# A change to a kernel

A Trainium2 kernel in Tile for eight cores. Each change is traced through the code before it is run; then its result is given, and at the end why.

## The inputs

From the reference program:

~~~python
kernel_name = 'mk_seq_postln_d1_jaxref_r4_a4bc7a'
~~~

The reference program's inputs, by name, type and shape, before any split over the cores:

~~~text
L0_attn_x: bfloat16 [8, 2048, 256]
L0_attn_W_in: bfloat16 [256, 1024]
L0_attn_conv_w: bfloat16 [512, 1, 4]
L0_attn_conv_b: bfloat16 [512]
L0_attn_W_xproj: bfloat16 [512, 33]
L0_attn_A_log: bfloat16 [512, 16]
L0_attn_D: bfloat16 [512]
L0_attn_W_out: bfloat16 [512, 256]
L0_ffn_w_gate: bfloat16 [704, 256]
L0_ffn_w_up: bfloat16 [704, 256]
L0_ffn_w_down: bfloat16 [256, 704]
~~~

## The kernel

This version passes the check below.

~~~python
import concourse.bass as bass
import concourse.tile as tile
from concourse import mybir
from concourse.masks import make_identity
ACTF = mybir.ActivationFunctionType
ALU = mybir.AluOpType
AX = mybir.AxisListType
BF = mybir.dt.bfloat16
F32 = mybir.dt.float32
F16 = mybir.dt.float16
U16 = mybir.dt.uint16
NT = 16
DI = 512
I = 704
PE_CONV = (2, 3)
FPAY = 352 + 192
def input_shard_spec():
    c = ("core_a", "core_b", "hbm")
    return {
        "L0_attn_x": (c, None, None),
        "L0_ffn_w_gate": (c, None),
        "L0_ffn_w_up": (c, None),
        "L0_ffn_w_down": (c, None),
    }
def kernel(tc, ins, outs):
    nc = tc.nc
    out = outs[0]
    x = ins["L0_attn_x"]
    groups = [list(range(8))]
    with (
        tc.sbuf_pool(name="const", bufs=1) as cp,
        tc.sbuf_pool(name="work", bufs=2) as wp,
        tc.psum_pool(name="psA", bufs=4) as psA,
        tc.psum_pool(name="psG", bufs=2) as psG,
    ):
        x_sb = cp.tile([128, NT, 256], BF, name="x_sb")
        xv = x[0].rearrange("(n p) d -> p n d", p=128)
        for q in range(4):
            eng = nc.sync if q % 2 == 0 else nc.scalar
            eng.dma_start(out=x_sb[:, q * 4:(q + 1) * 4, :], in_=xv[:, q * 4:(q + 1) * 4, :])
        win = cp.tile([128, 2, 1024], BF, name="win")
        nc.scalar.dma_start(out=win[:], in_=ins["L0_attn_W_in"].rearrange("(k p) n -> p k n", p=128))
        cw = cp.tile([128, 4, 4], BF, name="cw")
        nc.gpsimd.dma_start(out=cw[:], in_=ins["L0_attn_conv_w"].rearrange("(a p) o j -> p a (o j)", p=128))
        cbD = cp.tile([128, 2, 4], BF, name="cbD")
        nc.gpsimd.dma_start(out=cbD[:, 0, :], in_=ins["L0_attn_conv_b"].rearrange("(a p) -> p a", p=128))
        nc.gpsimd.dma_start(out=cbD[:, 1, :], in_=ins["L0_attn_D"].rearrange("(a p) -> p a", p=128))
        wgu = cp.tile([88, 2, 256], BF, name="wgu")
        nc.sync.dma_start(out=wgu[:, 0, :], in_=ins["L0_ffn_w_gate"][:, :])
        nc.sync.dma_start(out=wgu[:, 1, :], in_=ins["L0_ffn_w_up"][:, :])
        wdn = cp.tile([32, 704], BF, name="wdn")
        nc.sync.dma_start(out=wdn[:], in_=ins["L0_ffn_w_down"][:, :])
        wx = cp.tile([128, 4, 33], BF, name="wx")
        nc.gpsimd.dma_start(out=wx[:], in_=ins["L0_attn_W_xproj"].rearrange("(a p) n -> p a n", p=128))
        wout = cp.tile([128, 4, 256], BF, name="wout")
        nc.sync.dma_start(out=wout[:], in_=ins["L0_attn_W_out"].rearrange("(a p) n -> p a n", p=128))
        ident = cp.tile([128, 128], BF, name="ident")
        make_identity(nc, ident[:])
        mhalf = cp.tile([128, 4], F32, name="mhalf")
        nc.gpsimd.memset(mhalf[:], -0.5)
        cwf = cp.tile([128, 4, 4], F32, name="cwf")
        nc.vector.tensor_copy(cwf[:], cw[:])
        cbDf = cp.tile([128, 2, 4], F32, name="cbDf")
        nc.vector.tensor_copy(cbDf[:], cbD[:])
        warm = psG.tile([128, 1024], F32, name="warm", tag="g")
        for _ in range(24):
            nc.tensor.matmul(warm[:, :128], lhsT=ident[:], rhs=ident[:], start=True, stop=True)
        dgc = cp.tile([128, 4, 4, 128], BF, name="dgc")
        dgD = cp.tile([128, 4, 128], BF, name="dgD")
        for a in range(4):
            for j in range(4 if a in PE_CONV else 0):
                nc.gpsimd.tensor_scalar(dgc[:, a, j, :], ident[:], cwf[:, a, j:j + 1], None, op0=ALU.mult)
            nc.gpsimd.tensor_scalar(dgD[:, a, :], ident[:], cbDf[:, 1, a:a + 1], None, op0=ALU.mult)
        xT = cp.tile([128, 2, 2048], BF, name="xT")
        for c in range(4):
            p = psA.tile([128, 2, 512], BF, name="pxT", tag="a")
            for k in range(2):
                for u in range(4):
                    nc.tensor.transpose(p[:, k, u * 128:(u + 1) * 128],
                                        x_sb[:, c * 4 + u, k * 128:(k + 1) * 128], ident[:])
            nc.vector.tensor_copy(xT[:, :, c * 512:(c + 1) * 512], p[:])
        def quant_rows(src, P, nb, dst, tag):
            am = wp.tile([P, nb], F32, name="am" + tag)
            nc.vector.tensor_reduce(am[:], src, axis=AX.X, op=ALU.max, apply_absolute_value=True)
            sc = wp.tile([P, nb], F32, name="sc" + tag)
            nc.vector.tensor_scalar(sc[:], am[:], 1.0 / 6.0, 1e-12, op0=ALU.mult, op1=ALU.max)
            rs = wp.tile([P, nb], F32, name="rs" + tag)
            nc.vector.tensor_scalar(rs[:], sc[:], 16384.0, None, op0=ALU.mult)
            s2 = wp.tile([P, nb], F32, name="s2" + tag)
            nc.vector.tensor_copy(s2[:], rs[:])
            nc.vector.reciprocal(rs[:], rs[:])
            q = wp.tile([P, nb, 16], F16, name="q" + tag)
            nc.vector.tensor_tensor(q[:], src, rs[:].unsqueeze(2).broadcast_to([P, nb, 16]), op=ALU.mult)
            qu = q[:].bitcast(U16)
            nc.vector.tensor_scalar(qu, qu, 255.0, None, op0=ALU.add)
            nc.vector.tensor_scalar(qu, qu, 0xFE00, None, op0=ALU.bitwise_and)
            nc.vector.tensor_tensor(dst, q[:], s2[:].unsqueeze(2).broadcast_to([P, nb, 16]), op=ALU.mult)
        wguq = cp.tile([88, 2, 16, 16], BF, name="wguq")
        for w in range(2):
            quant_rows(wgu[:, w, :].rearrange("p (b j) -> p b j", j=16), 88, 16,
                       wguq[:, w].rearrange("p j b -> p b j"), "g")
        wdnq = cp.tile([32, 16, 44], BF, name="wdnq")
        quant_rows(wdn[:].rearrange("p (b j) -> p b j", j=16), 32, 44,
                   wdnq[:].rearrange("p j b -> p b j"), "d")
        mine = cp.tile([128, FPAY], BF, name="mine")
        nc.vector.memset(mine[:], 0.0)
        pt = psA.tile([128, 1024], BF, name="pt", tag="a")
        wguf = wguq[:].rearrange("p w j b -> p w (j b)")
        wdnf = wdnq[:].rearrange("p j b -> p (j b)")
        for w in range(2):
            for k in range(2):
                o = (w * 2 + k) * 88
                nc.tensor.transpose(pt[:, o:o + 88], wguf[:, w, k * 128:(k + 1) * 128], ident[:88, :88])
        for kk in range(6):
            n = 128 if kk < 5 else 64
            o = 352 + kk * 32
            nc.tensor.transpose(pt[:n, o:o + 32], wdnf[:, kk * 128:kk * 128 + n], ident[:32, :32])
        nc.vector.tensor_copy(mine[:, :352 + 160], pt[:, :352 + 160])
        nc.vector.tensor_copy(mine[:64, 352 + 160:], pt[:64, 352 + 160:FPAY])
        wall = cp.tile([128, 8, FPAY], BF, name="wall")
        with tc.collective(replica_groups=groups, shared_outs=[wall[:]], sems=1, stream="w") as cc:
            (recv,) = cc.sems
            inc = cc.remote_dma_broadcast_einops(wall[:], mine[:], remote_sem=recv, repeat="R p f -> S p R f")
            cc.wait_inc(recv, inc, acquire=[wall[:]])
        xp = cp.tile([128, 4, 2056], BF, name="xp", tag="R0")
        xc = cp.tile([128, 4, 2048], BF, name="xc")
        sz = cp.tile([128, 4, 2048], BF, name="sz")
        xct = cp.tile([128, NT, 512], BF, name="xct", tag="R1")
        ssm = cp.tile([128, NT, 33], F32, name="ssm")
        nc.gpsimd.memset(xp[:, :, 0:3], 0.0)
        def inproj(col0, h):
            p = psG.tile([128, 1024], F32, name="pin", tag="g")
            for s in range(2):
                for k in range(2):
                    t0 = h * 1024 + s * 512
                    nc.tensor.matmul(p[:, s * 512:(s + 1) * 512], lhsT=win[:, k, col0:col0 + 128],
                                     rhs=xT[:, k, t0:t0 + 512], start=(k == 0), stop=(k == 1))
            return p
        def xproj(a, h):
            p = inproj(a * 128, h)
            nc.scalar.copy(xp[:, a, 3 + h * 1024:3 + (h + 1) * 1024], p[:])
        def conv_pe(a, h):
            p2 = psG.tile([128, 1024], F32, name="pcv", tag="g")
            for s in range(2):
                t0 = h * 1024 + s * 512
                for j in range(4):
                    nc.tensor.matmul(p2[:, s * 512:(s + 1) * 512], lhsT=dgc[:, a, j, :],
                                     rhs=xp[:, a, t0 + j:t0 + j + 512], start=(j == 0), stop=(j == 3))
            nc.scalar.activation(xc[:, a, h * 1024:(h + 1) * 1024], p2[:], ACTF.Silu, bias=cbDf[:, 0, a:a + 1])
        def conv_dve(a, h):
            t0 = h * 1024
            acc = wp.tile([128, 1024], BF, name="cacc")
            nc.vector.tensor_scalar(acc[:], xp[:, a, t0:t0 + 1024], cwf[:, a, 0:1], None, op0=ALU.mult)
            for j in range(1, 4):
                pr = wp.tile([128, 1024], BF, name="cpr")
                nc.vector.tensor_scalar(pr[:], xp[:, a, t0 + j:t0 + j + 1024], cwf[:, a, j:j + 1], None, op0=ALU.mult)
                nc.vector.tensor_tensor(acc[:], acc[:], pr[:], op=ALU.add)
            nc.scalar.activation(xc[:, a, t0:t0 + 1024], acc[:], ACTF.Silu, bias=cbDf[:, 0, a:a + 1])
        def ssm_half(h):
            pss = psA.tile([128, 8, 33], F32, name="pss", tag="a")
            for u in range(8):
                t = h * 8 + u
                for a in range(4):
                    nc.tensor.matmul(pss[:, u, :], lhsT=xc[:, a, t * 128:(t + 1) * 128], rhs=wx[:, a, :],
                                     start=(a == 0), stop=(a == 3))
            nc.vector.tensor_copy(ssm[:, h * 8:(h + 1) * 8, :], pss[:])
        def trans_half(h):
            for u2 in range(4):
                p = psA.tile([128, 2, 512], BF, name="pxc", tag="a")
                for v in range(2):
                    t = h * 8 + u2 * 2 + v
                    for a in range(4):
                        nc.tensor.transpose(p[:, v, a * 128:(a + 1) * 128], xc[:, a, t * 128:(t + 1) * 128], ident[:])
                t = h * 8 + u2 * 2
                nc.vector.tensor_copy(xct[:, t:t + 2, :], p[:])
        def zproj(a, h):
            p = inproj(512 + a * 128, h)
            nc.scalar.activation(sz[:, a, h * 1024:(h + 1) * 1024], p[:], ACTF.Silu)
        for h in range(2):
            for a in range(4):
                xproj(a, h)
                if a in PE_CONV:
                    conv_pe(a, h)
                else:
                    conv_dve(a, h)
            if h == 1:
                for a in range(4):
                    zproj(a, 0)
            ssm_half(h)
            trans_half(h)
        delta = cp.tile([128, NT], F32, name="delta")
        nc.scalar.activation(delta[:], ssm[:, :, 0], ACTF.Softplus)
        dB = cp.tile([128, NT, 16], BF, name="dB")
        nc.vector.scalar_tensor_tensor(dB[:], ssm[:, :, 1:17], 1.0 / 2048.0,
                                       delta[:].unsqueeze(2).broadcast_to([128, NT, 16]),
                                       op0=ALU.mult, op1=ALU.mult)
        Cb = cp.tile([128, NT, 16], BF, name="Cb")
        nc.gpsimd.tensor_copy(Cb[:], ssm[:, :, 17:33])
        CT = cp.tile([16, 2048], BF, name="CT")
        for c in range(2):
            p = psA.tile([16, 1024], BF, name="pCT", tag="a")
            for u in range(8):
                nc.tensor.transpose(p[:, u * 128:(u + 1) * 128], Cb[:, c * 8 + u, :], ident[:])
            nc.vector.tensor_copy(CT[:, c * 1024:(c + 1) * 1024], p[:])
        ph = psA.tile([16, 512], F32, name="ph", tag="a")
        for t in range(NT):
            nc.tensor.matmul(ph[:], lhsT=dB[:, t, :], rhs=xct[:, t, :], start=(t == 0), stop=(t == NT - 1))
        hT = cp.tile([16, 512], BF, name="hT")
        nc.vector.tensor_copy(hT[:], ph[:])
        for a in range(4):
            zproj(a, 1)
        def quant(src, nb, dst, tag):
            am = wp.tile([128, 2, nb], F32, name="qam" + tag)
            nc.vector.tensor_reduce(am[:], src.rearrange("p u j b -> p u b j"), axis=AX.X, op=ALU.max,
                                    apply_absolute_value=True)
            sb = wp.tile([128, 2, nb], BF, name="qsb" + tag)
            nc.vector.tensor_scalar(sb[:], am[:], 16384.0 / 6.0, 16384e-12, op0=ALU.mult, op1=ALU.max)
            rb = wp.tile([128, 2, nb], BF, name="qrb" + tag)
            with nc.allow_low_precision(reason="bf16 block scale"):
                nc.vector.reciprocal(rb[:], sb[:])
            q = wp.tile([128, 2, 16, nb], F16, name="qq" + tag)
            nc.vector.tensor_tensor(q[:], src, rb[:].unsqueeze(2).broadcast_to([128, 2, 16, nb]), op=ALU.mult)
            qu = q[:].bitcast(U16)
            nc.vector.tensor_scalar(qu, qu, 255.0, None, op0=ALU.add)
            nc.vector.tensor_scalar(qu, qu, 0xFE00, None, op0=ALU.bitwise_and)
            eng = nc.gpsimd if tag == "h" else nc.vector
            eng.tensor_tensor(dst, q[:], sb[:].unsqueeze(2).broadcast_to([128, 2, 16, nb]), op=ALU.mult)
        def rstd_of(mv, tag):
            ve = wp.tile([128, 2], F32, name="ve" + tag)
            nc.vector.tensor_scalar(ve[:], mv[:, :, 1], 1e-5, None, op0=ALU.add)
            rstd = wp.tile([128, 2], F32, name="rstd" + tag)
            nc.gpsimd.tensor_tensor(rstd[:], ve[:], mhalf[:, :2], op=ALU.pow)
            nmr = wp.tile([128, 2], F32, name="nmr" + tag)
            nc.vector.scalar_tensor_tensor(nmr[:], mv[:, :, 0], -1.0, rstd[:], op0=ALU.mult, op1=ALU.mult)
            return rstd, nmr
        x1s, x1qTs, hqs, obs = {}, {}, {}, {}
        def stage_a(pr):
            t0 = pr * 256
            g = wp.tile([128, 4, 256], BF, name="g")
            for a2 in range(2):
                p = psA.tile([128, 2, 256], F32, name="py", tag="a")
                for v in range(2):
                    a = a2 * 2 + v
                    nc.tensor.matmul(p[:, v, :], lhsT=hT[:, a * 128:(a + 1) * 128], rhs=CT[:, t0:t0 + 256],
                                     start=True, stop=False)
                    nc.tensor.matmul(p[:, v, :], lhsT=dgD[:, a, :], rhs=xc[:, a, t0:t0 + 256],
                                     start=False, stop=True)
                nc.vector.tensor_tensor(g[:, a2 * 2:a2 * 2 + 2, :], p[:], sz[:, a2 * 2:a2 * 2 + 2, t0:t0 + 256], op=ALU.mult)
            p = psA.tile([128, 2, 256], F32, name="pat", tag="a")
            mv = wp.tile([128, 2, 2], F32, name="mv1")
            for v in range(2):
                for a in range(4):
                    nc.tensor.matmul(p[:, v, :], lhsT=g[:, a, v * 128:(v + 1) * 128], rhs=wout[:, a, :],
                                     start=(a == 0), stop=False)
                for k in range(2):
                    nc.tensor.matmul(p[:, v, k * 128:(k + 1) * 128], lhsT=xT[:, k, t0 + v * 128:t0 + (v + 1) * 128],
                                     rhs=ident[:], start=False, stop=(k == 1))
                st = wp.tile([128, 6], F32, name="st1")
                nc.vector.bn_stats(st[:], p[:, v, :])
                nc.vector.bn_aggr(mv[:, v, :], st[:])
            rstd, nmr = rstd_of(mv, "1")
            x1 = wp.tile([128, 2, 16, 16], BF, name="x1", bufs=4)
            for v in range(2):
                nc.scalar.activation(x1[:, v].rearrange("p j b -> p b j"),
                                     p[:, v].rearrange("p (b j) -> p b j", j=16),
                                     ACTF.Identity, scale=rstd[:, v:v + 1], bias=nmr[:, v:v + 1])
            x1s[pr] = x1
            x1q = wp.tile([128, 2, 16, 16], BF, name="x1q")
            quant(x1[:], 16, x1q[:], "x")
            x1qT = wp.tile([128, 2, 256], BF, name="x1qT", bufs=3)
            x1qTs[pr] = x1qT
            p = psA.tile([128, 2, 256], BF, name="pxq", tag="a")
            x1qf = x1q[:].rearrange("p u j b -> p u (j b)")
            for k in range(2):
                for v in range(2):
                    nc.tensor.transpose(p[:, k, v * 128:(v + 1) * 128], x1qf[:, v, k * 128:(k + 1) * 128], ident[:])
            nc.scalar.copy(x1qT[:], p[:])
        def stage_b(pr):
            x1qT = x1qTs.pop(pr)
            hh = wp.tile([128, 2, 16, 44], BF, name="hh")
            for v in range(2):
                pg = psG.tile([128, 2, 512], F32, name="pg", tag="g")
                pu = psG.tile([128, 2, 512], F32, name="pu", tag="g")
                for w, pp in ((0, pg), (1, pu)):
                    for hf in range(2):
                        for k in range(2):
                            o = w * 176 + k * 88
                            nc.tensor.matmul(pp[:, hf, :352], lhsT=x1qT[:, k, v * 128:(v + 1) * 128],
                                             rhs=wall[:, hf * 4:hf * 4 + 4, o:o + 88],
                                             start=(k == 0), stop=(k == 1))
                sg = wp.tile([128, 2, 352], BF, name="sg")
                nc.scalar.activation(sg[:], pg[:, :, :352], ACTF.Silu)
                nc.vector.tensor_tensor(
                    hh[:, v].rearrange("p j (f b) -> p f b j", f=2),
                    pu[:, :, :352].rearrange("p f (b j) -> p f b j", j=16),
                    sg[:].rearrange("p f (b j) -> p f b j", j=16), op=ALU.mult)
            hq = wp.tile([128, 2, 16, 44], BF, name="hq")
            hqs[pr] = hq
            quant(hh[:], 44, hq[:], "h")
        def stage_c(pr):
            x1 = x1s.pop(pr)
            hqf = hqs.pop(pr)[:].rearrange("p u j b -> p u (j b)")
            if pr % 2 == 0:
                obs[pr // 2] = wp.tile([128, 4, 256], BF, name="ob")
            ob = obs[pr // 2]
            mv = wp.tile([128, 2, 2], F32, name="mv2")
            r2 = wp.tile([128, 2, 256], F32, name="r2")
            for v in range(2):
                p = psA.tile([128, 6, 128], BF, name="phq", tag="a")
                for kk in range(6):
                    n = 128 if kk < 5 else 64
                    nc.tensor.transpose(p[:n, kk, :], hqf[:, v, kk * 128:kk * 128 + n], ident[:])
                hqT = wp.tile([128, 6, 128], BF, name="hqT")
                nc.scalar.copy(hqT[:, :5, :], p[:, :5, :])
                nc.scalar.copy(hqT[:64, 5, :], p[:64, 5, :])
                pd = psA.tile([128, 256], F32, name="pd", tag="a")
                for kk in range(6):
                    n = 128 if kk < 5 else 64
                    nc.tensor.matmul(pd[:], lhsT=hqT[:n, kk, :],
                                     rhs=wall[:n, :, 352 + kk * 32:352 + kk * 32 + 32],
                                     start=(kk == 0), stop=(kk == 5))
                nc.vector.tensor_tensor(r2[:, v].rearrange("p (b j) -> p b j", j=16),
                                        pd[:].rearrange("p (b j) -> p b j", j=16),
                                        x1[:, v].rearrange("p j b -> p b j"), op=ALU.add)
                st = wp.tile([128, 6], F32, name="st2")
                nc.vector.bn_stats(st[:], r2[:, v, :])
                nc.vector.bn_aggr(mv[:, v, :], st[:])
            rstd, nmr = rstd_of(mv, "2")
            for v in range(2):
                nc.gpsimd.tensor_scalar(ob[:, (pr % 2) * 2 + v, :], r2[:, v, :], rstd[:, v:v + 1], nmr[:, v:v + 1],
                                        op0=ALU.mult, op1=ALU.add)
            if pr % 2 == 0:
                return
            c = pr // 2
            every = cp.tile([128, 8, 1024], BF, name=f"every{c}", tag=f"R{c % 2}")
            with tc.collective(replica_groups=groups, shared_outs=[every[:]], sems=1, stream="o") as cc:
                (recv,) = cc.sems
                inc = cc.remote_dma_broadcast_einops(every[:], ob[:].rearrange("p u f -> p (u f)"), remote_sem=recv,
                                                     repeat="R p f -> S p R f")
                cc.wait_inc(recv, inc, acquire=[every[:]])
            for r in range(8):
                nc.sync.dma_start(out=out[r, c * 512:(c + 1) * 512, :].rearrange("(u p) f -> p u f", p=128),
                                  in_=every[:, r, :].rearrange("p (u f) -> p u f", f=256))
        NP = NT // 2
        for s in range(NP + 3):
            if s < NP:
                stage_a(s)
            if 0 <= s - 1 < NP:
                stage_b(s - 1)
            if 0 <= s - 3 < NP:
                stage_c(s - 3)
~~~

## The check

Each version is built for the chip and then run in the instruction-level simulator with its race detector on. The run must end, and the outputs must be finite and agree with the reference within bounds. A version can fail by a data race, a semaphore race, a deadlock, NaN or inf, wrong values, a read of memory that it has not written, or a refusal by the build. The simulator fills memory that was never written with NaN and refuses most reads of bytes that still belong to an earlier tile. Tile gives a tile its slot at its first write; tiles of one tag take their slots in the order in which the code first writes them, while other ready work may be reordered; a deadlock over slots is found when the kernel is built. The race detector takes semaphore waits and drains, with what follows from them, as order. Queue order serves between TensorE's matmuls and transposes, except in the row-tile case below; on another engine it does not order a compute instruction's write after an earlier compute instruction's read, whatever the distance. It also counts as data races, when nothing orders them, two engines on one PSUM bank and 32-partition quadrant, reads included; two matmuls from different row tiles of one tiling mode into one bank and quadrant; and two Pool instructions in which different Q7 cores both read or both write the same 16 partitions, the cores being counted from each operand's start partition. A wait on an engine's compute instruction covers its earlier compute instructions. Most reads of SBUF or PSUM bytes last written under another tensor's name are refused, padding included.

## Change 1, to the kernel above

~~~diff
--- before.py
+++ after.py
@@ -13,6 +13,7 @@
 DI = 512
 I = 704
 PE_CONV = (2, 3)
+RND = 1.5 * 2.0 ** 32
 FPAY = 352 + 192
 def input_shard_spec():
     c = ("core_a", "core_b", "hbm")
@@ -99,29 +100,37 @@
         for w in range(2):
             quant_rows(wgu[:, w, :].rearrange("p (b j) -> p b j", j=16), 88, 16,
                        wguq[:, w].rearrange("p j b -> p b j"), "g")
-        wdnq = cp.tile([32, 16, 44], BF, name="wdnq")
+        wdnq = cp.tile([32, 768], BF, name="wdnq")
         quant_rows(wdn[:].rearrange("p (b j) -> p b j", j=16), 32, 44,
-                   wdnq[:].rearrange("p j b -> p b j"), "d")
+                   wdnq[:, :704].rearrange("p (j b) -> p b j", j=16), "d")
+        nc.vector.tensor_copy(wdnq[:, 704:], wdnq[:, 640:704])
         mine = cp.tile([128, FPAY], BF, name="mine")
-        nc.vector.memset(mine[:], 0.0)
         pt = psA.tile([128, 1024], BF, name="pt", tag="a")
         wguf = wguq[:].rearrange("p w j b -> p w (j b)")
-        wdnf = wdnq[:].rearrange("p j b -> p (j b)")
         for w in range(2):
             for k in range(2):
                 o = (w * 2 + k) * 88
                 nc.tensor.transpose(pt[:, o:o + 88], wguf[:, w, k * 128:(k + 1) * 128], ident[:88, :88])
         for kk in range(6):
-            n = 128 if kk < 5 else 64
             o = 352 + kk * 32
-            nc.tensor.transpose(pt[:n, o:o + 32], wdnf[:, kk * 128:kk * 128 + n], ident[:32, :32])
-        nc.vector.tensor_copy(mine[:, :352 + 160], pt[:, :352 + 160])
-        nc.vector.tensor_copy(mine[:64, 352 + 160:], pt[:64, 352 + 160:FPAY])
+            nc.tensor.transpose(pt[:, o:o + 32], wdnq[:, kk * 128:(kk + 1) * 128], ident[:32, :32])
+        nc.vector.tensor_copy(mine[:], pt[:, :FPAY])
         wall = cp.tile([128, 8, FPAY], BF, name="wall")
         with tc.collective(replica_groups=groups, shared_outs=[wall[:]], sems=1, stream="w") as cc:
             (recv,) = cc.sems
             inc = cc.remote_dma_broadcast_einops(wall[:], mine[:], remote_sem=recv, repeat="R p f -> S p R f")
             cc.wait_inc(recv, inc, acquire=[wall[:]])
+        wgp = cp.tile([128, 4, 16, 44], BF, name="wgp")
+        wgs = wall[:, :, :352].rearrange("p (q e) (m c) -> p q e m c", e=2, c=88)
+        wgd = wgp[:].rearrange("p m j (q b) -> p m q j b", q=4)
+        def regather():
+            for q in range(4):
+                ev, od = wgs[:, q, 0], wgs[:, q, 1]
+                d = wgd[:, :, q]
+                nc.gpsimd.tensor_copy(d[:, :, :, 0:5], ev[:, :, 0:80].rearrange("p m (b j) -> p m j b", j=16))
+                nc.gpsimd.tensor_copy(d[:, :, 0:8, 5], ev[:, :, 80:88])
+                nc.gpsimd.tensor_copy(d[:, :, 8:16, 5], od[:, :, 0:8])
+                nc.gpsimd.tensor_copy(d[:, :, :, 6:11], od[:, :, 8:88].rearrange("p m (b j) -> p m j b", j=16))
         xp = cp.tile([128, 4, 2056], BF, name="xp", tag="R0")
         xc = cp.tile([128, 4, 2048], BF, name="xc")
         sz = cp.tile([128, 4, 2048], BF, name="sz")
@@ -209,34 +218,51 @@
         nc.vector.tensor_copy(hT[:], ph[:])
         for a in range(4):
             zproj(a, 1)
-        def quant(src, nb, dst, tag):
+        regather()
+        S = {}
+        def scales(src, nb, tag, st):
             am = wp.tile([128, 2, nb], F32, name="qam" + tag)
             nc.vector.tensor_reduce(am[:], src.rearrange("p u j b -> p u b j"), axis=AX.X, op=ALU.max,
                                     apply_absolute_value=True)
-            sb = wp.tile([128, 2, nb], BF, name="qsb" + tag)
+            sb = wp.tile([128, 2, nb], BF, name="qsb" + tag, bufs=3)
             nc.vector.tensor_scalar(sb[:], am[:], 16384.0 / 6.0, 16384e-12, op0=ALU.mult, op1=ALU.max)
+            st["sb" + tag] = sb
+        def fp4(src, nb, tag, st):
+            sb = st["sb" + tag]
             rb = wp.tile([128, 2, nb], BF, name="qrb" + tag)
             with nc.allow_low_precision(reason="bf16 block scale"):
                 nc.vector.reciprocal(rb[:], sb[:])
-            q = wp.tile([128, 2, 16, nb], F16, name="qq" + tag)
+            q = wp.tile([128, 2, 16, nb], F16, name="qq" + tag, bufs=3)
             nc.vector.tensor_tensor(q[:], src, rb[:].unsqueeze(2).broadcast_to([128, 2, 16, nb]), op=ALU.mult)
             qu = q[:].bitcast(U16)
-            nc.vector.tensor_scalar(qu, qu, 255.0, None, op0=ALU.add)
-            nc.vector.tensor_scalar(qu, qu, 0xFE00, None, op0=ALU.bitwise_and)
-            eng = nc.gpsimd if tag == "h" else nc.vector
-            eng.tensor_tensor(dst, q[:], sb[:].unsqueeze(2).broadcast_to([128, 2, 16, nb]), op=ALU.mult)
-        def rstd_of(mv, tag):
+            nc.vector.tensor_scalar(qu, qu, RND, RND, op0=ALU.add, op1=ALU.subtract)
+            st["q" + tag] = q
+        def rescale(nb, tag, dst, st):
+            sb, q = st.pop("sb" + tag), st.pop("q" + tag)
+            nc.gpsimd.tensor_tensor(dst, q[:], sb[:].unsqueeze(2).broadcast_to([128, 2, 16, nb]), op=ALU.mult)
+        def stats(p, tag, st):
+            mv = wp.tile([128, 2, 2], F32, name="mv" + tag)
+            for v in range(2):
+                b6 = wp.tile([128, 6], F32, name="st" + tag)
+                nc.vector.bn_stats(b6[:], p[:, v, :])
+                nc.vector.bn_aggr(mv[:, v, :], b6[:])
             ve = wp.tile([128, 2], F32, name="ve" + tag)
             nc.vector.tensor_scalar(ve[:], mv[:, :, 1], 1e-5, None, op0=ALU.add)
             rstd = wp.tile([128, 2], F32, name="rstd" + tag)
             nc.gpsimd.tensor_tensor(rstd[:], ve[:], mhalf[:, :2], op=ALU.pow)
+            st["mv" + tag], st["rstd" + tag] = mv, rstd
+        def normalise(p, tag, dst, st):
+            mv, rstd = st.pop("mv" + tag), st.pop("rstd" + tag)
             nmr = wp.tile([128, 2], F32, name="nmr" + tag)
             nc.vector.scalar_tensor_tensor(nmr[:], mv[:, :, 0], -1.0, rstd[:], op0=ALU.mult, op1=ALU.mult)
-            return rstd, nmr
-        x1s, x1qTs, hqs, obs = {}, {}, {}, {}
-        def stage_a(pr):
+            for v in range(2):
+                o, i = dst(v), p[:, v]
+                if len(o.shape) == 3:
+                    i = i.rearrange("p (b j) -> p b j", j=16)
+                nc.scalar.activation(o, i, ACTF.Identity, scale=rstd[:, v:v + 1], bias=nmr[:, v:v + 1])
+        def y_mm(st, pr):
             t0 = pr * 256
-            g = wp.tile([128, 4, 256], BF, name="g")
+            st["py"] = []
             for a2 in range(2):
                 p = psA.tile([128, 2, 256], F32, name="py", tag="a")
                 for v in range(2):
@@ -245,90 +271,83 @@
                                      start=True, stop=False)
                     nc.tensor.matmul(p[:, v, :], lhsT=dgD[:, a, :], rhs=xc[:, a, t0:t0 + 256],
                                      start=False, stop=True)
+                st["py"].append(p)
+        def y_gate(st, pr):
+            t0 = pr * 256
+            g = wp.tile([128, 4, 256], BF, name="g")
+            for a2, p in enumerate(st.pop("py")):
                 nc.vector.tensor_tensor(g[:, a2 * 2:a2 * 2 + 2, :], p[:], sz[:, a2 * 2:a2 * 2 + 2, t0:t0 + 256], op=ALU.mult)
+            st["g"] = g
+        def attn_mm(st, pr):
+            g = st.pop("g")
             p = psA.tile([128, 2, 256], F32, name="pat", tag="a")
-            mv = wp.tile([128, 2, 2], F32, name="mv1")
             for v in range(2):
+                nc.tensor.matmul(p[:, v, :], lhsT=ident[:], rhs=x_sb[:, pr * 2 + v, :], start=True, stop=False)
                 for a in range(4):
                     nc.tensor.matmul(p[:, v, :], lhsT=g[:, a, v * 128:(v + 1) * 128], rhs=wout[:, a, :],
-                                     start=(a == 0), stop=False)
-                for k in range(2):
-                    nc.tensor.matmul(p[:, v, k * 128:(k + 1) * 128], lhsT=xT[:, k, t0 + v * 128:t0 + (v + 1) * 128],
-                                     rhs=ident[:], start=False, stop=(k == 1))
-                st = wp.tile([128, 6], F32, name="st1")
-                nc.vector.bn_stats(st[:], p[:, v, :])
-                nc.vector.bn_aggr(mv[:, v, :], st[:])
-            rstd, nmr = rstd_of(mv, "1")
-            x1 = wp.tile([128, 2, 16, 16], BF, name="x1", bufs=4)
-            for v in range(2):
-                nc.scalar.activation(x1[:, v].rearrange("p j b -> p b j"),
-                                     p[:, v].rearrange("p (b j) -> p b j", j=16),
-                                     ACTF.Identity, scale=rstd[:, v:v + 1], bias=nmr[:, v:v + 1])
-            x1s[pr] = x1
-            x1q = wp.tile([128, 2, 16, 16], BF, name="x1q")
-            quant(x1[:], 16, x1q[:], "x")
-            x1qT = wp.tile([128, 2, 256], BF, name="x1qT", bufs=3)
-            x1qTs[pr] = x1qT
+                                     start=False, stop=(a == 3))
+            st["pat"] = p
+        def x1q_T(st):
             p = psA.tile([128, 2, 256], BF, name="pxq", tag="a")
-            x1qf = x1q[:].rearrange("p u j b -> p u (j b)")
+            x1qf = st.pop("x1q")[:].rearrange("p u j b -> p u (j b)")
             for k in range(2):
                 for v in range(2):
                     nc.tensor.transpose(p[:, k, v * 128:(v + 1) * 128], x1qf[:, v, k * 128:(k + 1) * 128], ident[:])
+            x1qT = wp.tile([128, 2, 256], BF, name="x1qT", bufs=3)
             nc.scalar.copy(x1qT[:], p[:])
-        def stage_b(pr):
-            x1qT = x1qTs.pop(pr)
-            hh = wp.tile([128, 2, 16, 44], BF, name="hh")
+            st["x1qT"] = x1qT
+        def gu(st, v):
+            x1qT = st["x1qT"]
+            if v == 0:
+                st["sg"] = wp.tile([128, 2, 704], BF, name="sg")
+                st["up"] = wp.tile([128, 2, 704], BF, name="up")
+            for w, key in ((0, "sg"), (1, "up")):
+                pp = psG.tile([128, 2, 512], F32, name="pg", tag="g")
+                for hf in range(2):
+                    for k in range(2):
+                        nc.tensor.matmul(pp[:, hf, :352], lhsT=x1qT[:, k, v * 128:(v + 1) * 128],
+                                         rhs=wgp[:, w * 2 + k, hf * 8:hf * 8 + 8, :],
+                                         start=(k == 0), stop=(k == 1))
+                dst = st[key][:, v].rearrange("p (f n) -> p f n", f=2)
+                if w == 0:
+                    nc.scalar.activation(dst, pp[:, :, :352], ACTF.Silu)
+                else:
+                    nc.scalar.copy(dst, pp[:, :, :352])
+        def hmul(st):
+            hh = wp.tile([128, 2, 16, 44], BF, name="hh", bufs=3)
+            nc.vector.tensor_tensor(hh[:].rearrange("p u j b -> p u (j b)"), st.pop("up")[:], st.pop("sg")[:], op=ALU.mult)
+            st["hh"] = hh
+        def hq_T(st):
+            hqf = st.pop("hq")[:].rearrange("p u j b -> p u (j b)")
+            hqT = wp.tile([128, 11, 128], BF, name="hqT")
+            p = psA.tile([128, 6, 128], BF, name="phq", tag="a")
+            nc.tensor.transpose(p[:, 0, :], hqf[:, :, 640:], ident[:])
+            for kk in range(5):
+                nc.tensor.transpose(p[:, 1 + kk, :], hqf[:, 0, kk * 128:(kk + 1) * 128], ident[:])
+            nc.scalar.copy(hqT[:, :6, :], p[:])
+            p = psA.tile([128, 5, 128], BF, name="phr", tag="a")
+            for kk in range(5):
+                nc.tensor.transpose(p[:, kk, :], hqf[:, 1, kk * 128:(kk + 1) * 128], ident[:])
+            nc.scalar.copy(hqT[:, 6:, :], p[:])
+            st["hqT"] = hqT
+        def down_mm(st):
+            hqT, x1 = st.pop("hqT"), st.pop("x1")
+            p = psA.tile([128, 2, 256], F32, name="pd", tag="a")
             for v in range(2):
-                pg = psG.tile([128, 2, 512], F32, name="pg", tag="g")
-                pu = psG.tile([128, 2, 512], F32, name="pu", tag="g")
-                for w, pp in ((0, pg), (1, pu)):
-                    for hf in range(2):
-                        for k in range(2):
-                            o = w * 176 + k * 88
-                            nc.tensor.matmul(pp[:, hf, :352], lhsT=x1qT[:, k, v * 128:(v + 1) * 128],
-                                             rhs=wall[:, hf * 4:hf * 4 + 4, o:o + 88],
-                                             start=(k == 0), stop=(k == 1))
-                sg = wp.tile([128, 2, 352], BF, name="sg")
-                nc.scalar.activation(sg[:], pg[:, :, :352], ACTF.Silu)
-                nc.vector.tensor_tensor(
-                    hh[:, v].rearrange("p j (f b) -> p f b j", f=2),
-                    pu[:, :, :352].rearrange("p f (b j) -> p f b j", j=16),
-                    sg[:].rearrange("p f (b j) -> p f b j", j=16), op=ALU.mult)
-            hq = wp.tile([128, 2, 16, 44], BF, name="hq")
-            hqs[pr] = hq
-            quant(hh[:], 44, hq[:], "h")
-        def stage_c(pr):
-            x1 = x1s.pop(pr)
-            hqf = hqs.pop(pr)[:].rearrange("p u j b -> p u (j b)")
+                nc.tensor.matmul(p[:, v, :], lhsT=ident[:], rhs=x1[:, v].rearrange("p j b -> p b j"),
+                                 start=True, stop=False)
+                for kk in range(5):
+                    nc.tensor.matmul(p[:, v, :], lhsT=hqT[:, 1 + v * 5 + kk, :],
+                                     rhs=wall[:, :, 352 + kk * 32:352 + kk * 32 + 32], start=False, stop=False)
+                nc.tensor.matmul(p[:, v, :], lhsT=hqT[v * 64:(v + 1) * 64, 0, :],
+                                 rhs=wall[v * 64:(v + 1) * 64, :, 352 + 160:352 + 192], start=False, stop=True)
+            st["pd"] = p
+        obs = {}
+        def out_norm(st, pr):
             if pr % 2 == 0:
                 obs[pr // 2] = wp.tile([128, 4, 256], BF, name="ob")
             ob = obs[pr // 2]
-            mv = wp.tile([128, 2, 2], F32, name="mv2")
-            r2 = wp.tile([128, 2, 256], F32, name="r2")
-            for v in range(2):
-                p = psA.tile([128, 6, 128], BF, name="phq", tag="a")
-                for kk in range(6):
-                    n = 128 if kk < 5 else 64
-                    nc.tensor.transpose(p[:n, kk, :], hqf[:, v, kk * 128:kk * 128 + n], ident[:])
-                hqT = wp.tile([128, 6, 128], BF, name="hqT")
-                nc.scalar.copy(hqT[:, :5, :], p[:, :5, :])
-                nc.scalar.copy(hqT[:64, 5, :], p[:64, 5, :])
-                pd = psA.tile([128, 256], F32, name="pd", tag="a")
-                for kk in range(6):
-                    n = 128 if kk < 5 else 64
-                    nc.tensor.matmul(pd[:], lhsT=hqT[:n, kk, :],
-                                     rhs=wall[:n, :, 352 + kk * 32:352 + kk * 32 + 32],
-                                     start=(kk == 0), stop=(kk == 5))
-                nc.vector.tensor_tensor(r2[:, v].rearrange("p (b j) -> p b j", j=16),
-                                        pd[:].rearrange("p (b j) -> p b j", j=16),
-                                        x1[:, v].rearrange("p j b -> p b j"), op=ALU.add)
-                st = wp.tile([128, 6], F32, name="st2")
-                nc.vector.bn_stats(st[:], r2[:, v, :])
-                nc.vector.bn_aggr(mv[:, v, :], st[:])
-            rstd, nmr = rstd_of(mv, "2")
-            for v in range(2):
-                nc.gpsimd.tensor_scalar(ob[:, (pr % 2) * 2 + v, :], r2[:, v, :], rstd[:, v:v + 1], nmr[:, v:v + 1],
-                                        op0=ALU.mult, op1=ALU.add)
+            normalise(st.pop("pd"), "2", lambda v: ob[:, (pr % 2) * 2 + v, :], st)
             if pr % 2 == 0:
                 return
             c = pr // 2
@@ -343,9 +362,49 @@
                                   in_=every[:, r, :].rearrange("p (u f) -> p u f", f=256))
         NP = NT // 2
         for s in range(NP + 3):
-            if s < NP:
-                stage_a(s)
-            if 0 <= s - 1 < NP:
-                stage_b(s - 1)
-            if 0 <= s - 3 < NP:
-                stage_c(s - 3)
+            A = s if s < NP else None
+            B = s - 1 if 0 <= s - 1 < NP else None
+            Q = s - 2 if 0 <= s - 2 < NP else None
+            C = s - 3 if 0 <= s - 3 < NP else None
+            if A is not None:
+                S[A] = {}
+                y_mm(S[A], A)
+            if C is not None:
+                hq_T(S[C])
+            if Q is not None:
+                scales(S[Q]["hh"][:], 44, "h", S[Q])
+            if B is not None:
+                gu(S[B], 0)
+            if A is not None:
+                y_gate(S[A], A)
+            if C is not None:
+                down_mm(S[C])
+            if A is not None:
+                attn_mm(S[A], A)
+            if Q is not None:
+                fp4(S[Q]["hh"][:], 44, "h", S[Q])
+            if A is not None:
+                stats(S[A]["pat"], "1", S[A])
+            if C is not None:
+                stats(S[C]["pd"], "2", S[C])
+            if A is not None:
+                x1 = wp.tile([128, 2, 16, 16], BF, name="x1", bufs=5)
+                S[A]["x1"] = x1
+                normalise(S[A].pop("pat"), "1", lambda v: x1[:, v].rearrange("p j b -> p b j"), S[A])
+            if B is not None:
+                gu(S[B], 1)
+            if Q is not None:
+                hq = wp.tile([128, 2, 16, 44], BF, name="hq")
+                rescale(44, "h", hq[:], S[Q])
+                S[Q]["hq"] = hq
+            if C is not None:
+                out_norm(S[C], C)
+            if B is not None:
+                hmul(S[B])
+            if A is not None:
+                scales(x1[:], 16, "x", S[A])
+                fp4(x1[:], 16, "x", S[A])
+                x1q = wp.tile([128, 2, 16, 16], BF, name="x1q")
+                rescale(16, "x", x1q[:], S[A])
+                S[A]["x1q"] = x1q
+                x1q_T(S[A])
~~~

### Trace

1. The diff, hunk by hunk.
 - `RND = 1.5 * 2.0 ** 32`, a new immediate.
 - `wdnq` becomes [32, 768], with columns 704:768 copied from 640:704. The memset of `mine` goes. Six full 128-column transposes go into `pt`, followed by one copy.
 - `wgp` [128,4,16,44] and `regather` (Pool copies out of `wall`).
 - `quant` and `rstd_of` split into `scales`, `fp4`, `rescale`, `stats`, `normalise`. The x-side rescale moves to Pool.
 - The stages split into `y_mm`, `y_gate`, `attn_mm`, `x1q_T`, `gu`, `hmul`, `hq_T`, `down_mm`, `out_norm`, touching tags "a" and "g".
 - The loop interleaves A=s, B=s-1, Q=s-2, C=s-3.

2. Who writes all of `mine`? `nc.vector.tensor_copy(mine[:], pt[:, :FPAY])` reads 544 columns on 128 partitions. The gate/up transposes give [128,88] at o=0, 88, 176, 264, ending at 352. The down transposes give [128,32] at 352, 384, ..., 512, ending at 544. For kk=5 the input is columns 640:768, written by `quant_rows` (up to 704) and by the added copy. Every byte is written, so the memset is not missed. Partitions 64..127 of columns 512:544 now duplicate partitions 0..63.

3. Does `regather` place the columns correctly? Inner index i=R*88+c must go to (j,b) with i=b*16+j. A pair of ranks has 176 columns, or 11 blocks. Even 0:80 goes to b 0..4. Even 80:88 goes to b 5, j 0..7. Odd 0:8 goes to b 5, j 8..15. Odd 8:88 goes to b 6..10. For q=3 the offset is b=33, ending at 43. Index m=w*2+k matches the payload's `(w * 2 + k) * 88`. All 44 b values are written. The operands are SBUF with at most three free dims, and Pool may touch them. They read `wall` after `acquire=[wall[:]]`.

4. `gu`: rhs `wgp[:, w * 2 + k, hf * 8:hf * 8 + 8, :]` is 8*44=352 columns into one bank at `pp[:, hf, :352]`. The destination splits 704 as 2*352, so the flat order is (j b), which `hmul` copies through to `hh` unchanged. `up` is now rounded to bf16, a small extra error beside an FP4 step.

5. Is the rounding by RND valid? At 1.5*2^32 the fp32 spacing is 2^(32-23)=512. The u16 pattern is rounded to a multiple of 512 and the subtraction is exact. The old code added 255 and masked 0xFE00, so only exact ties differ (half to even against half down). The Trainium skill's VectorE page states fp32 internal compute with integers exact below 2^24, so the u16 inputs enter exactly. q peaks near 6/16384, so the sign bit stays and no carry leaves 16 bits.

6. `attn_mm` replaces xT with `rhs=x_sb[:, pr * 2 + v, :]` through `ident`. Token t=n*128+p and n=pr*2+v, so the rows match. The first matmul has start=True and the last wout matmul stops. The v=1 start clears bits in the shared bank after v=0's group has ended, and the v=0 data stays.

7. `hq_T`: slot 0 holds the transpose of `hqf[:, :, 640:]`, 2*64=128 columns, so partition v*64+i holds row v, position 640+i. Slots 1..5 hold v=0 and 6..10 hold v=1, matching `1 + v * 5 + kk`. A two-dim stationary free pattern fits the ISA's multi-dim tensor. The printed lines show no rule against it.

8. `down_mm` closes each v with K=64 operands: v=0 on partitions 0..63, v=1 on 64..127, both lhsT and rhs. The values agree by steps 2 and 7. `pd` [128,2,256] F32 is 2048 bytes, one bank, so both row tiles write the same bank and quadrants. Is that a row-tile race? The order on the queue is: tile at row 0 (v=0), then the ident matmul over all 128 rows with start=True, five more 128-row matmuls, then the tile at row 64 (v=1). The collision rule concerns different row tiles of one tiling mode. Each neighbour here pairs a 64-row matmul with a full-array one, another mode, for which queue order serves. The v=0 tile precedes the full matmuls and these precede the v=1 tile, so the two are ordered through six matmuls that occupy all rows. The skill's TensorE page states that matmuls start and complete in program order. What remains is whether the detector follows that chain or judges the pair alone; the text given favours the chain without settling it.

9. Next `pd` in the same slot: its first matmul waits for the release by `stats` and `normalise`, so the old row-64 tile is past. Different slots are different banks.

10. Tag "a", 4 slots, for a middle trip s=4: py0, py1, phq, phr, pd, pat, pxq. phq and phr are freed by scalar copies in `hq_T`. pd needs one of the earlier ones freed, and `y_gate` stands before it. pat needs g from `y_gate`. pxq needs phq, phr or a later one, all with readers emitted earlier. On the next trip py0 and py1 need slots whose readers are all above. First trips have only A, and the last (s=10) only C. No cycle. Tag "g": each `pg` is read by a scalar op before the second next one. 2*2 banks plus 4 make 8.

11. SBUF lifetimes: x1 lives from s to `down_mm` at s+3, and `down_mm` stands before the new x1, so in code order at most 3 of 5 are live. hh is made at s=B+1 and read in the next trip, with 3 slots. hq is read one trip later, with 2 slots; x1qT likewise, with 3. sg and up are written by `gu` v=0 and v=1 and then read by `hmul`. Keys: `pd` is read by `stats` and popped in `out_norm`; `mv` and `rstd` are popped in `normalise`. No key is read before it is set.

12. `normalise` for C writes `ob[:, idx, :]`, two dims, so the rearrange is skipped. For A the three-dim branch applies. ScalarE reads PSUM and writes SBUF, with `rstd` and `nmr` as [128,1] pointers. VectorE and ScalarE on one bank are serialised by Tile. Space grows by roughly 30 KiB from a modest base, far from 208 KiB.

13. Forecast: the layouts, lifetimes and slots hold. The riskiest new access is the pair of K=64 matmuls in one `pd` bank, and the line that closes it is the full-array `lhsT=ident[:], rhs=x1[:, v]...` matmul with its five successors between them. A pass is expected, with a row-tile race as the main alternative.

Verdict before the run: it passes the check (chance of passing: 62 in 100).

### Result

The version was refused by the build.

~~~text
AssertionError: matmul: the stationary operand (lhsT) lowers to [[1408, 128], [704, 2], [1, 64]], which must be a [K, M] pattern with exactly one free dimension (got 3 dims including the partition dim); slice or rearrange lhsT so its free dims merge (the compiler back end: "RHS AP can only have one free dimension")
~~~

## Trying a fix

The refused operand is a stationary one: partition step 1408 over 128 rows, then [704, 2] and [1, 64]. Only `nc.tensor.transpose(p[:, 0, :], hqf[:, :, 640:], ident[:])` in `hq_T`, added by the change, has that shape. A row of `hq` holds 2 * 16 * 44 = 1408 elements, the two tokens lie 704 apart, and `640:` leaves 64 of each. The step 704 is not 64, so the two free dims cannot merge, while the build allows lhsT exactly one. Step 7 of the trace accepted this pattern. A repair can supply the same 128 columns at unit step, token 0 first, since `down_mm` reads partitions v*64 onward of slot 0. A small copy into a [128, 2, 64] tile does so and keeps the single transpose. The other printed stationary operands each have one free dim or fixed indices; `rhs` operands are moving ones.

~~~diff
--- before.py
+++ after.py
@@ -322,5 +322,7 @@
             hqT = wp.tile([128, 11, 128], BF, name="hqT")
             p = psA.tile([128, 6, 128], BF, name="phq", tag="a")
-            nc.tensor.transpose(p[:, 0, :], hqf[:, :, 640:], ident[:])
+            hqe = wp.tile([128, 2, 64], BF, name="hqe")
+            nc.vector.tensor_copy(hqe[:], hqf[:, :, 640:])
+            nc.tensor.transpose(p[:, 0, :], hqe[:].rearrange("p u i -> p (u i)"), ident[:])
             for kk in range(5):
                 nc.tensor.transpose(p[:, 1 + kk, :], hqf[:, 0, kk * 128:(kk + 1) * 128], ident[:])
~~~

The rows of `hqe` are contiguous, so its two free dims merge to [1, 128] and slot 0 receives the same values. The new tag takes 2 * 256 bytes per partition, and each slot is freed by a transpose in its own trip, so no slot cycle arises. The main risk was hidden by the refusal: the two K=64 matmuls in `down_mm` on different row tiles of one bank, which the full-array matmuls between them should order. The rounding by `RND` is also untested. Chance of passing: 66 in 100.

The patched version failed with a data race.

~~~text
concourse.bass_interp.WorkerRaceCondition: Worker process crashed during simulation: 1 (exit code 1), 2 (exit code 1), 3 (exit code 1), 4 (exit code 1), 5 (exit code 1), 6 (exit code 1), 7 (exit code 1), 8 (exit code 1)
Worker 1 raised bass_rust.PsumBankConflict: PSUM bank conflict (core 0): PE WRITE(pd_973) and the earlier PE WRITE(pd_973) both use PSUM bank 2, partitions 0-31, and nothing orders them: the earlier instruction is PE instruction #908 and engine PE is only synchronized with PE instructions through #878. PSUM collision: two Tensor Engine matmuls from different row tiles (stationary operands at SBUF partitions 0 and 64, tiling mode 64x128) write the same PSUM bank quadrant (partitions 0-127 and 0-127) without ordering. The PE array runs different row tiles of one tiling mode concurrently; on trn2 [cut]
[cut]
~~~

### A second try, on top of the first

The first fault is gone: the build accepts `hqe` and the run reaches `pd`, where a second fault that the refusal hid now shows. In `down_mm` the last matmul of each v has lhsT `hqT[v * 64:(v + 1) * 64, 0, :]`, so the stationary operands start at partitions 0 and 64, both in mode 64x128, and both write all 128 partitions of the one bank of `pd`. The detector reports PE instruction #908 and a later one as unordered, PE being synchronized only through #878: the six full-array matmuls between them do not serve as order, against step 8. The message is cut. The repair puts both tails on one row tile. A transpose of columns 576:704 of each token leaves 640:704 on partitions 64 to 127, where `wall` already holds the duplicated weights. A second `pd` bank would instead cost another slot of tag "a".

~~~diff
--- before.py
+++ after.py
@@ -320,16 +320,11 @@
         def hq_T(st):
             hqf = st.pop("hq")[:].rearrange("p u j b -> p u (j b)")
-            hqT = wp.tile([128, 11, 128], BF, name="hqT")
-            p = psA.tile([128, 6, 128], BF, name="phq", tag="a")
-            hqe = wp.tile([128, 2, 64], BF, name="hqe")
-            nc.vector.tensor_copy(hqe[:], hqf[:, :, 640:])
-            nc.tensor.transpose(p[:, 0, :], hqe[:].rearrange("p u i -> p (u i)"), ident[:])
-            for kk in range(5):
-                nc.tensor.transpose(p[:, 1 + kk, :], hqf[:, 0, kk * 128:(kk + 1) * 128], ident[:])
-            nc.scalar.copy(hqT[:, :6, :], p[:])
-            p = psA.tile([128, 5, 128], BF, name="phr", tag="a")
-            for kk in range(5):
-                nc.tensor.transpose(p[:, kk, :], hqf[:, 1, kk * 128:(kk + 1) * 128], ident[:])
-            nc.scalar.copy(hqT[:, 6:, :], p[:])
+            hqT = wp.tile([128, 12, 128], BF, name="hqT")
+            for v in range(2):
+                p = psA.tile([128, 6, 128], BF, name="phq", tag="a")
+                for kk in range(6):
+                    c0 = kk * 128 if kk < 5 else 576
+                    nc.tensor.transpose(p[:, kk, :], hqf[:, v, c0:c0 + 128], ident[:])
+                nc.scalar.copy(hqT[:, v * 6:(v + 1) * 6, :], p[:])
             st["hqT"] = hqT
         def down_mm(st):
@@ -340,8 +335,8 @@
                                  start=True, stop=False)
                 for kk in range(5):
-                    nc.tensor.matmul(p[:, v, :], lhsT=hqT[:, 1 + v * 5 + kk, :],
+                    nc.tensor.matmul(p[:, v, :], lhsT=hqT[:, v * 6 + kk, :],
                                      rhs=wall[:, :, 352 + kk * 32:352 + kk * 32 + 32], start=False, stop=False)
-                nc.tensor.matmul(p[:, v, :], lhsT=hqT[v * 64:(v + 1) * 64, 0, :],
-                                 rhs=wall[v * 64:(v + 1) * 64, :, 352 + 160:352 + 192], start=False, stop=True)
+                nc.tensor.matmul(p[:, v, :], lhsT=hqT[64:128, v * 6 + 5, :],
+                                 rhs=wall[64:128, :, 352 + 160:352 + 192], start=False, stop=True)
             st["pd"] = p
         obs = {}
~~~

Both K=64 matmuls now start at partition 64, one row tile, so queue order serves between them and towards the full-array ones. Each transpose has one free dim of 128 columns, each bank of 1536 bytes is written in full before its copy, and tag "a" keeps its count of tiles. `hqT` grows by 256 bytes per slot while `hqe` goes. Left open are the final values, since no comparison has run yet, with `RND` and the bf16 `up`, and the later output trips. Chance of passing: 82 in 100.

The patched version passed the check.

The pass confirms that no matmul pair in `pd` still races and that the values, with `RND` and the bf16 `up`, agree within bounds; the patched version was not run on a chip. The patch cures both faults and gives up the packed tail: twelve transposes replace eleven. The first try's "should order" was refuted by its run. In the second forecast, "each bank of 1536 bytes" is wrong: the tile has 1536 bytes, a bank 2048.

## Why change 1 failed

The build's message gives the first rule: lhsT must be a [K, M] pattern with exactly one free dimension. Before the change, each hq transpose sliced a single token.

The detector's message gives the second: two matmuls from different row tiles of one tiling mode may not write one bank and quadrant unordered, and queue order does not serve. The old tail used `hqT[:n, kk, :]` with n = 64 for both tokens, always from partition 0.

On a chip. The build refuses this version, so no program exists and nothing reaches a chip.

The trace in hindsight. Step 7 reached the first faulty line and passed it: "A two-dim stationary free pattern fits the ISA's multi-dim tensor. The printed lines show no rule against it." It inferred legality from the general operand encoding and closed on the absence of a rule. The printed code offers a hint: its other stationary slices each have one free run, such as `x1qf[:, v, k * 128:(k + 1) * 128]`, while multi-dim slices appear as `rhs`, such as `wall[:, :, 352 + kk * 32:352 + kk * 32 + 32]`.

Step 8 found the second fault and argued it away. It took full-array matmuls in between as a chain and said that "the text given favours the chain without settling it". The check excepts row tiles from queue order, and the first try's run showed that the detector reports the pair in spite of the six matmuls between. Step 13 repeats both errors: it says that the layouts hold, and it names the full-array matmuls as what closes the risk.

Two smaller statements of the trace are also false, though neither caused a failure. Step 12 calls the space base modest and the total far from 208 KiB. Counting each tag at its largest tile times its bufs, the first kernel already takes about 176 KiB per partition and change 1 adds about 20 KiB, not the roughly 30 of step 12, so about 196 KiB of the 208 is used. Step 10 says that the first trips have only A; that holds for s=0 alone, since s=1 also runs B and s=2 also runs B and Q.

To carry over. When a change gives a transpose or matmul a stationary slice that spans an outer dim, write its [step, count] list and check that the free dims merge into one; a multi-dim `rhs` in the same kernel proves nothing for lhsT. When it splits K over partitions, check that any two matmuls of one tiling mode into one PSUM bank and quadrant share a row tile or are ordered by a semaphore wait or an explicit drain; full-array matmuls between them are not order for the check.
